# Attention prologue: a six-slot staging ring for the value stores, the first head pair loaded in two column halves, and score units started one value tile earlier

A Trainium2 kernel in raw Bass, reviewed for correctness before it was run.

## The reference

~~~python
import numpy as np
import jax
import jax.numpy as jnp
def _softmax(x, axis=-1):
    return jax.nn.softmax(x, axis=axis)
def _gelu(x):
    return jax.nn.gelu(x, approximate=True)
def _silu(x):
    return jax.nn.silu(x)
def _sigmoid(x):
    return jax.nn.sigmoid(x)
def _layernorm(x, axis=-1, eps=1e-05):
    m = jnp.mean(x, axis=axis, keepdims=True)
    v = jnp.var(x, axis=axis, keepdims=True)
    return (x - m) / jnp.sqrt(v + eps)
def _scatter_add(tgt, idx, src, axis=0):
    return tgt.at[idx].add(src)
def _segment_sum(src, seg, n):
    return jax.ops.segment_sum(src, seg, n)
kernel_name = 'mk_prb_d1_jaxref_r4_515a58'
def setup_inputs(seed: int=0):
    np.random.seed(seed)
    _w = jnp.asarray
    def _L0_attn_setup():
        import jax, jax.numpy as jnp
        import numpy as np
        E2M1_GRID = jnp.array([0.0, 0.5, 1.0, 1.5, 2.0, 3.0, 4.0, 6.0], dtype=jnp.float32)
        E2M1_MIDS = (E2M1_GRID[1:] + E2M1_GRID[:-1]) / 2.0
        FP4_MAX = 6.0
        FP8_E4M3_MAX = 448.0
        def nvfp4_quant_dequant(w):
            O, I = w.shape
            w16 = w.reshape(O, I // 128, 8, 16)
            amax128 = jnp.max(jnp.abs(w16), axis=(-2, -1))
            outer = amax128 / (FP4_MAX * FP8_E4M3_MAX)
            outer = jnp.where(outer > 0, outer, 1.0)
            amax16 = jnp.max(jnp.abs(w16), axis=-1)
            inner = amax16 / FP4_MAX / outer[..., None]
            inner = inner.astype(jnp.float8_e4m3fn).astype(jnp.float32)
            scale = outer[..., None] * inner
            safe = jnp.where(scale > 0, scale, 1.0)[..., None]
            code = w16 / safe
            a = jnp.abs(code)
            idx = jnp.searchsorted(E2M1_MIDS, a)
            q = E2M1_GRID[idx] * jnp.sign(code)
            return (q * scale[..., None]).reshape(O, I)
        key = jax.random.key(seed)
        k0, k1, k2 = jax.random.split(key, 3)
        B, S, H = (2, 512, 512)
        hidden_states = jax.random.normal(k0, (B, S, H), dtype=jnp.float32)
        w_qkv = jax.random.normal(k1, (3 * H, H), dtype=jnp.float32) * 0.023
        w_o = jax.random.normal(k2, (H, H), dtype=jnp.float32) * 0.023
        w_qkv = nvfp4_quant_dequant(w_qkv)
        w_o = nvfp4_quant_dequant(w_o)
        return {'hidden_states': hidden_states, 'w_qkv': w_qkv, 'w_o': w_o}
    _L0_attn_in = _L0_attn_setup()
    def _L0_ffn_setup():
        import jax, jax.numpy as jnp
        import numpy as np
        BLOCK_SIZE = 32
        HIDDEN_SIZE = 512
        MLP_DIM = 4096
        NVFP4_LUT = jnp.array([0.0, 0.5, 1.0, 1.5, 2.0, 3.0, 4.0, 6.0, 0.0, -0.5, -1.0, -1.5, -2.0, -3.0, -4.0, -6.0], dtype=jnp.float32)
        def dequant_nvfp4(W_packed, scales, block=BLOCK_SIZE):
            N = W_packed.shape[0]
            low = W_packed & 15
            high = W_packed >> 4 & 15
            idx = jnp.stack([low, high], axis=-1).reshape(N, -1)
            vals = NVFP4_LUT[idx]
            K = vals.shape[1]
            vals = vals.reshape(N, K // block, block) * scales[:, :, None]
            return vals.reshape(N, K)
        key = jax.random.key(seed)
        ks = jax.random.split(key, 7)
        x = jax.random.normal(ks[0], (4, 32, HIDDEN_SIZE), dtype=jnp.float32)
        gate_W_packed = jax.random.randint(ks[1], (MLP_DIM, HIDDEN_SIZE // 2), 0, 64, dtype=jnp.int32)
        gate_scales = jax.random.uniform(ks[2], (MLP_DIM, HIDDEN_SIZE // BLOCK_SIZE), dtype=jnp.float32) * 0.1 + 0.001
        up_W_packed = jax.random.randint(ks[3], (MLP_DIM, HIDDEN_SIZE // 2), 0, 64, dtype=jnp.int32)
        up_scales = jax.random.uniform(ks[4], (MLP_DIM, HIDDEN_SIZE // BLOCK_SIZE), dtype=jnp.float32) * 0.1 + 0.001
        down_W_packed = jax.random.randint(ks[5], (HIDDEN_SIZE, MLP_DIM // 2), 0, 64, dtype=jnp.int32)
        down_scales = jax.random.uniform(ks[6], (HIDDEN_SIZE, MLP_DIM // BLOCK_SIZE), dtype=jnp.float32) * 0.1 + 0.001
        return {'x': x, 'gate_W_packed': gate_W_packed, 'gate_scales': gate_scales, 'up_W_packed': up_W_packed, 'up_scales': up_scales, 'down_W_packed': down_W_packed, 'down_scales': down_scales}
    _L0_ffn_in = _L0_ffn_setup()
    _d = {'L0_attn_hidden_states': _L0_attn_in['hidden_states'], 'L0_attn_w_qkv': _L0_attn_in['w_qkv'], 'L0_attn_w_o': _L0_attn_in['w_o'], 'L0_ffn_gate_W_packed': _L0_ffn_in['gate_W_packed'], 'L0_ffn_gate_scales': _L0_ffn_in['gate_scales'], 'L0_ffn_up_W_packed': _L0_ffn_in['up_W_packed'], 'L0_ffn_up_scales': _L0_ffn_in['up_scales'], 'L0_ffn_down_W_packed': _L0_ffn_in['down_W_packed'], 'L0_ffn_down_scales': _L0_ffn_in['down_scales']}
    _x0 = _d['L0_attn_hidden_states']
    _d['L0_attn_hidden_states'] = jax.random.normal(jax.random.fold_in(jax.random.key(seed), 1), (1, 2048, 512), dtype=_x0.dtype)
    del _x0
    return _d
def reference(L0_attn_hidden_states, L0_attn_w_qkv, L0_attn_w_o, L0_ffn_gate_W_packed, L0_ffn_gate_scales, L0_ffn_up_W_packed, L0_ffn_up_scales, L0_ffn_down_W_packed, L0_ffn_down_scales):
    def _L0_attn_ref(hidden_states, w_qkv, w_o):
        import jax, jax.numpy as jnp
        import numpy as np
        E2M1_GRID = jnp.array([0.0, 0.5, 1.0, 1.5, 2.0, 3.0, 4.0, 6.0], dtype=jnp.float32)
        E2M1_MIDS = (E2M1_GRID[1:] + E2M1_GRID[:-1]) / 2.0
        FP4_MAX = 6.0
        FP8_E4M3_MAX = 448.0
        def nvfp4_quant_dequant(w):
            O, I = w.shape
            w16 = w.reshape(O, I // 128, 8, 16)
            amax128 = jnp.max(jnp.abs(w16), axis=(-2, -1))
            outer = amax128 / (FP4_MAX * FP8_E4M3_MAX)
            outer = jnp.where(outer > 0, outer, 1.0)
            amax16 = jnp.max(jnp.abs(w16), axis=-1)
            inner = amax16 / FP4_MAX / outer[..., None]
            inner = inner.astype(jnp.float8_e4m3fn).astype(jnp.float32)
            scale = outer[..., None] * inner
            safe = jnp.where(scale > 0, scale, 1.0)[..., None]
            code = w16 / safe
            a = jnp.abs(code)
            idx = jnp.searchsorted(E2M1_MIDS, a)
            q = E2M1_GRID[idx] * jnp.sign(code)
            return (q * scale[..., None]).reshape(O, I)
        B, S, H = hidden_states.shape
        num_heads = 16
        head_dim = H // num_heads
        qkv = jnp.einsum('bsh,oh->bso', hidden_states, w_qkv)
        qkv = qkv.reshape(B, S, 3, num_heads, head_dim)
        qkv = jnp.transpose(qkv, (2, 0, 3, 1, 4))
        q, k, v = (qkv[0], qkv[1], qkv[2])
        scale = 1.0 / jnp.sqrt(jnp.float32(head_dim))
        scores = jnp.einsum('bhqd,bhkd->bhqk', q, k) * scale
        causal = jnp.tril(jnp.ones((S, S), dtype=bool))
        scores = jnp.where(causal, scores, jnp.finfo(scores.dtype).min)
        probs = jax.nn.softmax(scores, axis=-1)
        attn = jnp.einsum('bhqk,bhkd->bhqd', probs, v)
        attn = jnp.transpose(attn, (0, 2, 1, 3)).reshape(B, S, H)
        return jnp.einsum('bsh,oh->bso', attn, w_o)
    def _L0_ffn_ref(x, gate_W_packed, gate_scales, up_W_packed, up_scales, down_W_packed, down_scales):
        import jax, jax.numpy as jnp
        import numpy as np
        BLOCK_SIZE = 32
        HIDDEN_SIZE = 512
        MLP_DIM = 4096
        NVFP4_LUT = jnp.array([0.0, 0.5, 1.0, 1.5, 2.0, 3.0, 4.0, 6.0, 0.0, -0.5, -1.0, -1.5, -2.0, -3.0, -4.0, -6.0], dtype=jnp.float32)
        def dequant_nvfp4(W_packed, scales, block=BLOCK_SIZE):
            N = W_packed.shape[0]
            low = W_packed & 15
            high = W_packed >> 4 & 15
            idx = jnp.stack([low, high], axis=-1).reshape(N, -1)
            vals = NVFP4_LUT[idx]
            K = vals.shape[1]
            vals = vals.reshape(N, K // block, block) * scales[:, :, None]
            return vals.reshape(N, K)
        B, S, H = x.shape
        xt = x.reshape(B * S, H)
        Wg = dequant_nvfp4(gate_W_packed, gate_scales)
        Wu = dequant_nvfp4(up_W_packed, up_scales)
        Wd = dequant_nvfp4(down_W_packed, down_scales)
        gate = jnp.einsum('th,nh->tn', xt, Wg)
        up = jnp.einsum('th,nh->tn', xt, Wu)
        gelu = jnp.tanh(0.7978845608028654 * (gate + 0.044715 * gate ** 3)) * gate * 0.5 + gate * 0.5
        inter = gelu * up
        out = jnp.einsum('tn,hn->th', inter, Wd)
        return out.reshape(B, S, H)
    x = L0_attn_hidden_states
    xn = _layernorm(x, axis=-1)
    x = x + _L0_attn_ref(xn, L0_attn_w_qkv, L0_attn_w_o) + _L0_ffn_ref(xn, L0_ffn_gate_W_packed, L0_ffn_gate_scales, L0_ffn_up_W_packed, L0_ffn_up_scales, L0_ffn_down_W_packed, L0_ffn_down_scales)
    return x
_drawn_inputs = setup_inputs
def setup_inputs(seed=0):
    import zlib
    import numpy as np
    out = dict(_drawn_inputs(seed))
    spreads = {}
    factors = {'L0_attn_w_qkv': 8.0, 'L0_attn_w_o': 8.0}
    for name, (base, spread) in spreads.items():
        noise = np.random.default_rng([zlib.crc32(name.encode()), seed]).standard_normal(out[name].shape)
        drawn = base * np.exp(spread * noise) if base else spread * noise
        out[name] = jnp.asarray(drawn.astype(out[name].dtype))
    for name, factor in factors.items():
        out[name] = (out[name] * factor).astype(out[name].dtype)
    return out
~~~

## The kernel before

This version passed the check below.

Parts that the change does not touch are left out, as marked.

~~~python
import numpy as np
import concourse.bass as bass
from concourse import mybir
from contextlib import ExitStack
F32 = mybir.dt.float32
F32R = mybir.dt.float32r
BF16 = mybir.dt.bfloat16
F16 = mybir.dt.float16
I32 = mybir.dt.int32
ALU = mybir.AluOpType
ACT = mybir.ActivationFunctionType
AX = mybir.AxisListType
P = 128
S = 2048
H = 512
NH = 16
D = H // NH
MLP = 4096
KT = H // P
TT = S // P
W = 512
TC = S // W
EPS = 1e-5
MASKED = -float(2 ** 100)
NO_MAX = -3.0e38
V_FIRST = 2
SCALE = 1.0 / float(np.sqrt(np.float32(D)))
# ... lines 28 to 36 left out
def norm_and_project(nc, x, wqkv_t, qk_scratch, xn_lo_scratch, xn_hi, xn_lo, wv_hi, wv_lo, p_v, v_projected):
    LOADS = 4
    PER = TT // LOADS
    OT = 2 * KT
    UNITS = OT * TC
    SLOTS = 4
    with ExitStack() as ctx:
        def sb(name, shape, dt):
            return ctx.enter_context(nc.sbuf_tensor(name, shape, dt))
        def sem(name):
            return ctx.enter_context(nc.semaphore(name))
# ... lines 48 to 59 left out
        pt = ctx.enter_context(nc.psum_tensor("pt", [P, 2, W], F32))
        pj = ctx.enter_context(nc.psum_tensor("pj", [P, SLOTS, W], F32))
# ... lines 62 to 80 left out
        NORM_BEHIND = 0
        TURN_BEHIND = 3
        V_WEIGHTS_BEHIND = 2 * OT + 1
# ... lines 84 to 86 left out
        W_PARTS = [slice(ot * P, (ot + 1) * P) for ot in range(KT)] + [slice(H, 2 * H), slice(2 * H, 3 * H)]
        KEYS, VALUES = KT, KT + 1
# ... lines 89 to 95 left out
        def _(sp):
# ... lines 97 to 111 left out
            for u in range(UNITS):
# ... lines 113 to 116 left out
                for part, tile in ((0, out_hi), (1, out_lo)):
                    sp.dma_start(qk_scratch[ot // KT, part, rows, tc * W:(tc + 1) * W],
                                 tile[:, u % SLOTS, :].bitcast(F32)).then_inc(stored[u % SLOTS], 16)
                if ot == 0:
                    sp.wait_ge(xn_lo_made, (tc + 1) * PER)
# ... lines 122 to 124 left out
            for s in range(SLOTS):
                sp.wait_ge(stored[s], 32 * (UNITS // SLOTS))
        @block.gpsimd
        def _(pool):
# ... lines 129 to 137 left out
        @block.scalar
        def _(act):
            def root(i):
                act.wait_ge(stats_made, (2 * PER + 1) * (i + 1))
                cols = slice(i * PER, (i + 1) * PER)
                nc.scalar.activation(std[:, cols], var_eps[:, cols], ACT.Sqrt).then_inc(std_made, 1)
            def weights_hi(i):
                act.wait_ge(w_loaded[max(0, i - KT + 1)], 16)
                nc.scalar.activation(w_hi_to(i), w_sb[:, :, W_PARTS[i]], ACT.Copy).then_inc(w_hi_made, 1)
            def tokens_hi(tt):
                act.wait_ge(transposed, tt + 1)
                nc.scalar.activation(xn_hi[:, :, tt * P:(tt + 1) * P],
                                     bank_t(tt).rearrange("p (k t) -> p k t", k=KT),
                                     ACT.Copy).then_inc(xn_hi_made, 1)
            root(0)
            weights_hi(0)
# ... lines 154 to 157 left out
            for u in range(UNITS):
                act.wait_ge(projected, u + 1)
                if u >= SLOTS:
                    act.wait_ge(stored[u % SLOTS], 32 * (u // SLOTS))
                nc.scalar.activation(out_hi[:, u % SLOTS, :], pj[:, u % SLOTS, :], ACT.Copy).then_inc(hi_made, 1)
                tc, ot = divmod(u, OT)
                if ot == NORM_BEHIND and tc + 1 < TC:
# ... lines 165 to 170 left out
        def _(dve):
            def norm(i):
# ... lines 173 to 186 left out
                dve.wait_ge(std_made, i + 1)
                nc.vector.reciprocal(rstd[:, cols], std[:, cols]).then_inc(rstd_made, 1)
            def weights_lo(i):
                dve.wait_ge(w_hi_made, i + 1)
                nc.vector.tensor_tensor(w_lo_to(i), w_sb[:, :, W_PARTS[i]], w_hi_to(i).bitcast(F32),
                                        ALU.subtract).then_inc(w_lo_made, 1)
            def tokens_lo(tt):
                dve.wait_ge(xn_hi_made, tt + 1)
                cols = slice(tt * P, (tt + 1) * P)
                nc.vector.tensor_tensor(xn_lo[:, :, cols], bank_t(tt).rearrange("p (k t) -> p k t", k=KT),
                                        xn_hi[:, :, cols].bitcast(F32), ALU.subtract).then_inc(xn_lo_made, 1)
            norm(0)
            dve.wait_ge(rstd_made, 1)
# ... lines 200 to 219 left out
        def _(pe):
# ... lines 221 to 233 left out
            for u in range(UNITS):
# ... lines 235 to 239 left out
                if u >= SLOTS:
                    pe.wait_ge(lo_made, u - SLOTS + 1)
                o, t = slice(ot * P, (ot + 1) * P), slice(tc * W, (tc + 1) * W)
                for kt in range(KT):
                    last = mm3(nc, pj[:, u % SLOTS, :], w_hi[:, kt, o], w_lo[:, kt, o],
# ... lines 245 to 250 left out
                values(nc, p_v[:, tt, :], tt, xn_hi, xn_lo, wv_hi, wv_lo).then_inc(v_projected, 1)
def attention(nc, qk_scratch, v_scratch, sum_scratch, rsum_scratch, wo_t, wo_sb, attn_t, xn_hi, xn_lo, e_sb, wv_hi, wv_lo, p_v,
              v_projected):
    PAIRS = NH // 2
    PB = 2
    ROWS = 3 * D
    HALF = W // 2
    SUM_BUFS = 6
    GS = 4
    LEAD = 4
    PH = 1
    ST_BUFS = 3
    E_BUFS = 16
    S_BUFS = 4
    UNITS_GROUP = 8
    UNITS_FIRST = (20, 12)
    UNITS_AHEAD = 56
    TURN_LEAD = 1
    STEPS = [(qc, kt, max(0, kt * P - qc * W)) for qc in range(TC) for kt in range(4 * qc + 4)]
    NS = len(STEPS)
    NSTEP = PAIRS * NS
    NG = NSTEP // GS
    PIECES = 2 // PH
    CHUNK_END = {s: STEPS[s][0] for s in range(NS) if s + 1 == NS or STEPS[s + 1][0] != STEPS[s][0]}
    CHUNK_START = [next(s for s in range(NS) if STEPS[s][0] == qc) for qc in range(TC)]
    DIAG = [kt >= 4 * qc for qc, kt, _ in STEPS]
    UNITS = [(a, i, b, min(W, P * (i + 1) - b * W))
             for r in range(TC) for i in range(4 * r, 4 * r + 4) for b in range(r + 1) for a in range(2)]
    NU = len(UNITS)
    UNITS_TO = [sum(1 for a, i, b, w in UNITS if i < 4 * r + 4) for r in range(TC)]
    NUNIT = PAIRS * NU
    MASKED_UNITS = [n for n in range(NUNIT) if UNITS[n % NU][2] == UNITS[n % NU][1] // 4]
    BEHIND_V = {v: 4 if v == 6 else 5 for v in range(6, TT - 1)}
    FIRST_V = sum(BEHIND_V.values())
    FIRST = FIRST_V + LEAD * 2
    unit_end, done = [], FIRST
    for k in range(NG):
        done = min(NUNIT, max(done + UNITS_GROUP, min(done + UNITS_FIRST[min(k, 1)], UNITS_GROUP * (k + 1) + UNITS_AHEAD)))
        unit_end.append(done)
    def units_of(k):
        return list(range(unit_end[k - 1] if k else FIRST, unit_end[k]))
    BATCHES = {k: [] for k in range(-1, NG)}
    TURNS = {k: [] for k in range(-1, NG)}
    for p in range(PAIRS):
        for r in range(TC):
            last = p * NU + UNITS_TO[r]
            BATCHES[-1 if last <= FIRST else next(k for k in range(NG) if unit_end[k] >= last)].append((p, r))
            wanted = (p * NS + CHUNK_START[r] - LEAD) // GS
            TURNS[max(-1, -1 if p == 0 and r < 2 else wanted - TURN_LEAD)].append((p, r))
    turn_index = {}
    for k in range(-1, NG):
        for t in TURNS[k]:
            turn_index[t] = len(turn_index)
    ring = list(range(FIRST_V)) + TURNS[-1] + list(range(FIRST_V, FIRST))
    for k in range(NG):
        units = units_of(k)
        ring += units[:7 * len(units) // 8] + TURNS[k] + units[7 * len(units) // 8:]
    slot = {what: n for n, what in enumerate(ring)}
    ADDS, first_sum, sum_group, made, added_to = [], [], [], {}, []
    by_pool = by_vector = 0
    for k in range(NG):
# ... lines 312 to 314 left out
        else:
            ADDS.append([(2 * j + a, a, 2 * j + 1, 2 * j) for j in range(2) for a in range(2)])
        first_sum.append(len(sum_group))
        sum_group += [k] * (2 if diag else 4)
        for i, (m, a, _, _) in enumerate(ADDS[k]):
            vector = not units_of(k) and (a == 1 if diag else m >= 2)
            by_vector += vector
            by_pool += not vector
            made[k, i] = (vector, by_vector if vector else by_pool)
        added_to.append((by_pool, by_vector))
    def used_up(g, a):
        k, j = divmod(g, GS)
        return made[k, max(n for n, (_, b, y, x) in enumerate(ADDS[k]) if b == a and j in (x, y))]
    def piece(x):
        return x // PIECES, range(2) if PH == 2 else (x % 2,)
    with ExitStack() as ctx:
        def sb(name, shape, dt):
            return ctx.enter_context(nc.sbuf_tensor(name, shape, dt))
        def sem(name):
            return ctx.enter_context(nc.semaphore(name))
        q_stack = [[sb(f"q_stack{i}{a}", [P, S], F32R) for a in range(2)] for i in range(PB)]
        k_stack = [[sb(f"k_stack{i}{a}", [P, S], F32R) for a in range(2)] for i in range(PB)]
        v_stack = [sb(f"v_stack{i}", [P, TT, 2, D], F32) for i in range(PB)]
        e_sb = e_sb[:, :].rearrange("p (b w) -> p b w", w=W)
        e_sum = sb("e_sum", [P, SUM_BUFS, W], F32)
        ones = sb("ones", [P, D], F32)
        o_sb = sb("o_sb", [P, 2, 2, HALF], F32)
        rsum_rows = sb("rsum_rows", [P, S], F32)
        compact = sb("compact", [P, 2 * S // P], F32)
        rcompact = sb("rcompact", [P, 2 * S // P], F32)
        max_part = sb("max_part", [P, 2, TT, TC], F32)
        row_max = sb("row_max", [P, 2, TT], F32)
        rest1 = sb("rest1", [P, 2, TT], F32)
        rest2 = sb("rest2", [P, 2, TT], F32)
        max_cols = sb("max_cols", [P, TT, 2, D], BF16)
        ident = sb("ident_bf", [P, P], BF16)
        mask_k = sb("mask_k", [P, P], BF16)
        score_mask = sb("score_mask", [P, W], F32)
        recip = sb("recip", [P, W], F32)
        masked_scores = recip[:, :].bitcast(BF16).rearrange("p (b w) -> p b w", b=2)
        p_st3 = ctx.enter_context(nc.psum_tensor("p_st3", [P, W], F32))
        p_s = ctx.enter_context(nc.psum_tensor("p_s", [P, S_BUFS, W], F32))
        p_o = ctx.enter_context(nc.psum_tensor("p_o", [P, 2, HALF], F32))
        v_out = sem("v_out")
        v_stored = [sem(f"v_stored{i}") for i in range(2)]
        v_placed = [sem(f"v_placed{i}") for i in range(PB)]
        consts = sem("consts")
        filled = sem("filled")
        o_cleared = sem("o_cleared")
        qk_loaded = [[sem(f"qk_loaded{i}{a}") for a in range(2)] for i in range(PB)]
        v_loaded = [sem(f"v_loaded{i}") for i in range(PB)]
        scored = sem("scored")
        maxed = sem("maxed")
        row_maxed = sem("row_maxed")
        split_step = sem("split_step")
        max_split = sem("max_split")
        max_turned = sem("max_turned")
        max_rows = sem("max_rows")
        st_ready = sem("st_ready")
        exp_done = sem("exp_done")
        pool_summed = sem("pool_summed")
        vector_summed = sem("vector_summed")
        rows_done = sem("rows_done")
# ... lines 378 to 389 left out
        NC = 5
        NF = 2 * 2 * PB
        def bank_st(x):
            return p_v[:, x % ST_BUFS, :] if x % ST_BUFS < V_FIRST else p_st3[:, :]
        def exps_for(k, i):
            _, a, y, _ = ADDS[k][i]
            return (GS * k + y) * PIECES + a + 1
        def needs(k, i):
            m, a, _, x = ADDS[k][i]
            n = first_sum[k] + m
            if x is None:
                return 0, made[k, i - 2][1]
            return (sum_group[n - SUM_BUFS] + 1 if n >= SUM_BUFS else 0), 0
        def operands(k, i):
            m, a, y, x = ADDS[k][i]
            n, g = first_sum[k] + m, GS * k + y
            q0 = STEPS[g % NS][2]
            new = e_sb[:, (g * PIECES + a) % E_BUFS, 0:W - q0]
            if x is None:
                here = e_sum[:, n % SUM_BUFS, q0 - P:W - P]
                return here, here, new
            skip = q0 - STEPS[(GS * k + x) % NS][2]
            return e_sum[:, n % SUM_BUFS, 0:W - q0], e_sb[:, ((GS * k + x) * PIECES + a) % E_BUFS, skip:skip + W - q0], new
        def pooled_to(k, i):
            return max(count for j in range(i + 1) for vector, count in [made[k, j]] if not vector)
        def attn_rows(p, a, qc):
            cols = slice((p // 2) * S + qc * W, (p // 2) * S + (qc + 1) * W)
            return attn_t[(2 * (p % 2) + a) * D:(2 * (p % 2) + a + 1) * D, cols]
        def load_head(sp, p, a):
            rows = slice((2 * p + a) * D, (2 * p + a + 1) * D)
            for strip, (q_part, k_part) in enumerate(((0, 0), (0, 1), (1, 0))):
                to = slice(strip * D, (strip + 1) * D)
                sp.dma_start(q_stack[p % PB][a][to, :].bitcast(F32),
                             qk_scratch[0, q_part, rows, :]).then_inc(qk_loaded[p % PB][a], 16)
                sp.dma_start(k_stack[p % PB][a][to, :].bitcast(F32),
                             qk_scratch[1, k_part, rows, :]).then_inc(qk_loaded[p % PB][a], 16)
        def load_v(sp, p):
            sp.dma_start(v_stack[p % PB][:, :, :, :],
                         v_scratch[:, 2 * p:2 * p + 2, :].rearrange("(t p) h d -> p t h d", p=P)
                         ).then_inc(v_loaded[p % PB], 16)
        @block.sync
        def _(sp):
            load_head(sp, 0, 0)
            for v in range(TT):
                if v == 1:
                    load_head(sp, 0, 1)
                if v in (9, 11):
                    load_head(sp, 1, v // 11)
                sp.wait_ge(v_out, v + 1)
                sp.dma_start(v_scratch[v * P:(v + 1) * P, :, :],
                             o_sb[:, v % 2, :, :].rearrange("p b (h d) -> p (b h) d", d=D)).then_inc(v_stored[v % 2], 16)
            sp.dma_start(wo_sb[:, :, :], wo_t.rearrange("(k p) o -> p k o", p=P)).then_inc(wo_loaded, 16)
            def store_chunk(p, qc):
                c = p * TC + qc
                sp.wait_ge(o_copied, c + 1)
                for a in range(2):
                    for h in range(2):
                        rows = (2 * a + h) * D
                        sp.dma_start(attn_rows(p, a, qc)[:, h * HALF:(h + 1) * HALF],
                                     o_sb[rows:rows + D, c % 2, 0, :]).then_inc(o_stored[c % 2], 16)
                        first = qc * W + h * HALF
                        sp.dma_start(sum_scratch[2 * p + a:2 * p + a + 1, first:first + HALF],
                                     o_sb[rows:rows + 1, c % 2, 1, :]).then_inc(o_stored[c % 2], 16)
            def load_sums(p):
                for stored in o_stored:
                    sp.wait_ge(stored, 128 * (p + 1) * (TC // 2))
                if p:
                    sp.wait_ge(sums_inverted, p)
                sp.dma_start(compact[:, :], sum_scratch[2 * p:2 * p + 2, :].rearrange("h (a b) -> (h a) b", b=2 * S // P)
                             ).then_inc(sums_loaded, 16)
            def load_reciprocals(p):
                sp.wait_ge(sums_inverted, p + 1)
                sp.dma_start(rsum_scratch[2 * p:2 * p + 2, :].rearrange("h (a b) -> (h a) b", b=2 * S // P),
                             rcompact[:, :]).then_inc(rsums_out, 16)
                sp.wait_ge(rsums_out, 16 * (p + 1))
                if p >= 2:
                    sp.wait_ge(normalised, TC * (p - 1))
                for a in range(2):
                    rows = (2 * (p % 2) + a) * D
                    sp.dma_start(rsum_rows[rows:rows + D, :],
                                 rsum_scratch[2 * p + a, :].partition_broadcast(D)).then_inc(rows_loaded, 16)
            for p in range(PAIRS):
                if 0 < p < PAIRS - 1:
                    sp.wait_ge(st_ready, p * NS * PIECES)
                    for a in range(2):
                        load_head(sp, p + 1, a)
                    sp.wait_ge(pv_done, p * NS)
                    for stored in v_stored:
                        sp.wait_ge(stored, 16 * (TT // 2))
                    load_v(sp, p + 1)
                if p > 0:
                    store_chunk(p - 1, TC - 1)
                    load_sums(p - 1)
                if p < PAIRS - 1:
                    store_chunk(p, 0)
                if p > 0:
                    load_reciprocals(p - 1)
                if p < PAIRS - 1:
                    for qc in range(1, TC - 1):
                        store_chunk(p, qc)
            sp.wait_ge(wo_loaded, 16)
        @block.gpsimd
        def _(pool):
            nc.gpsimd.memset(ident[:, :], 0.0).then_inc(consts, 1)
            nc.gpsimd.memset(score_mask[:, :], 0.0).then_inc(consts, 1)
            nc.gpsimd.memset(mask_k[:, :], 0.0).then_inc(consts, 1)
            nc.gpsimd.memset(max_cols[:, :, :, :], 0.0).then_inc(consts, 1)
# ... lines 497 to 505 left out
            n = 0
            for i in range(PB):
                for k in k_stack[i]:
                    nc.gpsimd.memset(k[ROWS:P, :].bitcast(F32), 0.0).then_inc(filled, 1)
                    pool.wait_ge(filled, n + 1)
# ... lines 511 to 513 left out
            def sum_steps(k, part, before):
                if k < 0 or k >= NG:
                    return
                for i in range(len(ADDS[k]))[part]:
                    vector, count = made[k, i]
                    if not vector:
# ... lines 520 to 547 left out
            def normalise(p, qc, before, summed_before):
                rows = slice(2 * (p % 2) * D, (2 * (p % 2) + 2) * D)
                here = attn_t[rows, (p // 2) * S + qc * W:(p // 2) * S + (qc + 1) * W]
                pool.wait_ge(rows_loaded, 32 * (p + 1))
                pool.wait_ge(max_split, before)
                pool.wait_ge(pool_summed, summed_before)
                if p * TC + qc:
                    pool.wait_ge(normalised, p * TC + qc)
                nc.gpsimd.tensor_tensor(here, here, rsum_rows[rows, qc * W:(qc + 1) * W],
                                        ALU.mult).then_inc(normalised, 1)
            splits = products = 0
            for k in range(-1, NG):
                sum_steps(k, slice(2, None), products)
                if k >= 0:
                    sum_steps(k + 1, slice(0, 2), products)
                for p, r in BATCHES[k]:
                    split(p, r, products)
                    splits += 1
                if k < 0:
                    sum_steps(k + 1, slice(0, 2), products)
                p, s = divmod(GS * k, NS)
                if p > 0 and s in (12, 16, 24, 28):
                    normalise(p - 1, products % TC, splits, pooled_to(k + 1, 1) if k + 1 < NG else added_to[k][0])
                    products += 1
        @block.scalar
        def _(act):
            def max_row(p, r):
                act.wait_ge(max_turned, turn_index[p, r] + 1)
                for a in range(2):
                    nc.scalar.activation(q_stack[p % PB][a][ROWS:P, r * W:(r + 1) * W],
                                         p_s[(2 + a) * D:(3 + a) * D, slot[p, r] % S_BUFS, :],
                                         ACT.Copy).then_inc(max_rows, 1)
            def exps(x):
                g, heads = piece(x)
                if g >= NSTEP:
                    return
                w = W - STEPS[g % NS][2]
                act.wait_ge(st_ready, x + 1)
                if x >= E_BUFS:
                    old = piece(x - E_BUFS)[0]
                    act.wait_ge(pv_done, old + 1)
                    vector, count = used_up(old, (x - E_BUFS) % PIECES)
                    act.wait_ge(vector_summed if vector else pool_summed, count)
                    if STEPS[old % NS][1] == 4 * STEPS[old % NS][0]:
                        act.wait_ge(rows_done, old // GS + 1)
                nc.scalar.activation(e_sb[:, x % E_BUFS, 0:w], bank_st(x)[:, 0:w], ACT.Exp,
                                     scale=SCALE).then_inc(exp_done, 1)
            def copy_out(p, qc):
                c = p * TC + qc
                act.wait_ge(rows_done, (p * NS + CHUNK_START[qc]) // GS + qc + 1)
                if c < 2:
                    act.wait_ge(v_stored[c], 16 * (TT // 2))
                elif p == PAIRS - 1 and qc == 2:
                    act.wait_ge(divided, 4)
                else:
                    act.wait_ge(o_stored[c % 2], 128 * (c // 2))
                nc.scalar.activation(o_sb[:, c % 2, :, :], p_o[:, :, :], ACT.Copy).then_inc(o_copied, 1)
            def copy_out_before(k):
                p, s = divmod(GS * k - 1, NS)
                if k > 0 and s in CHUNK_END:
                    copy_out(p, CHUNK_END[s])
            def value_out(v):
                act.wait_ge(v_projected, v + 1)
                if v >= 2:
                    act.wait_ge(v_stored[v % 2], 16 * (v // 2))
                nc.scalar.activation(o_sb[:, v % 2, :, :].rearrange("p b w -> p (b w)"), bank_st(v), ACT.Copy).then_inc(v_out, 1)
                for i in range(PB):
                    nc.scalar.activation(v_stack[i][:, v, :, :],
                                         bank_st(v)[:, 2 * i * D:2 * (i + 1) * D].rearrange("p (a d) -> p a d", a=2),
                                         ACT.Copy).then_inc(v_placed[i], 1)
            for v in range(TT - 1):
                value_out(v)
            for t in TURNS[-1]:
                max_row(*t)
            value_out(TT - 1)
            for x in range(LEAD * PIECES):
                exps(x)
            for k in range(NG):
                x = (GS * k + LEAD) * PIECES
                for n in range(3):
                    exps(x + n)
                copy_out_before(k)
                for n in range(3, GS * PIECES):
                    exps(x + n)
# ... lines 632 to 634 left out
        def _(dve):
# ... lines 636 to 650 left out
            def join_parts(p, r):
                tiles = slice(4 * r, 4 * r + 4)
                dve.wait_ge(maxed, p * NU + UNITS_TO[r])
                if p:
                    dve.wait_ge(max_split, (p - 1) * TC + r + 1)
# ... lines 656 to 661 left out
            def divide(qc):
# ... lines 663 to 674 left out
                for a in range(2):
                    for h in range(2):
                        rows = slice((2 * a + h) * D, (2 * a + h + 1) * D)
                        nc.vector.tensor_tensor(attn_rows(p, a, qc)[:, h * HALF:(h + 1) * HALF], o[rows, 0, :],
                                                recip[rows, 0:HALF], ALU.mult).then_inc(divided, 1)
            def sum_steps(k):
                for i in range(len(ADDS[k])):
                    vector, count = made[k, i]
                    if vector:
# ... lines 684 to 690 left out
            for n in range(FIRST):
                unit_max(n)
                for p, r in BATCHES[-1]:
                    if n + 1 == UNITS_TO[r]:
                        join_parts(p, r)
            for k in range(NG):
                p, s = divmod(GS * k, NS)
                if p and s == 8:
                    invert_sums(p - 1)
                units = units_of(k)
                for n in units:
                    unit_max(n)
                    for p_, r in BATCHES[k]:
                        if n + 1 == p_ * NU + UNITS_TO[r]:
                            join_parts(p_, r)
                sum_steps(k)
                if p == PAIRS - 1 and s in (20, 24, 28):
                    divide({20: 0, 24: 1, 28: 2}[s])
            divide(TC - 1)
        @block.tensor
        def _(pe):
            def bank_free(n):
                before = ring[n - S_BUFS] if n >= S_BUFS else None
                if before in turn_index:
                    pe.wait_ge(max_rows, 2 * turn_index[before] + 2)
                elif before is not None:
                    pe.wait_ge(maxed, before + 1)
            def scores(n):
                p, u = divmod(n, NU)
                a, i, b, w = UNITS[u]
                if u < 2:
                    pe.wait_ge(qk_loaded[p % PB][a], 96 * (p // PB + 1))
                bank_free(slot[n])
                nc.tensor.matmul(p_s[:, slot[n] % S_BUFS, 0:w], q_stack[p % PB][a][0:ROWS, i * P:(i + 1) * P],
                                 k_stack[p % PB][a][0:ROWS, b * W:b * W + w], start=True, stop=True
                                 ).then_inc(scored, 1)
            def turn_max(p, r):
                n = slot[p, r]
                pe.wait_ge(max_split, p * TC + r + 1)
                bank_free(n)
                for t in range(W // P):
                    last = nc.tensor.matmul(p_s[2 * D:P, n % S_BUFS, t * P:(t + 1) * P],
                                            max_cols[:, 4 * r + t, :, :].rearrange("p a d -> p (a d)"), ident[:, :],
                                            start=True, stop=True)
                last.then_inc(max_turned, 1)
            def scores_t(x):
                g, (a,) = piece(x)
                if g >= NSTEP:
                    return
                p, s = divmod(g, NS)
# ... lines 741 to 745 left out
                else:
                    pe.wait_ge(v_placed[1], TT)
                last = nc.tensor.matmul(bank_st(x)[:, 0:W - q0], k_stack[p % PB][a][:, kt * P:(kt + 1) * P],
                                        q_stack[p % PB][a][:, qc * W + q0:(qc + 1) * W], start=True,
                                        stop=not DIAG[s])
                if not DIAG[s]:
                    last.then_inc(st_ready, 1)
            def mask_t(x):
                if piece(x)[0] < NSTEP:
                    nc.tensor.matmul(bank_st(x)[:, 0:P], ident[:, :], mask_k[:, :], start=False,
                                     stop=True).then_inc(st_ready, 1)
            def product_v(g):
                p, s = divmod(g, NS)
                qc, kt, q0 = STEPS[s]
                if s == 0 and p < PB:
                    pe.wait_ge(v_placed[p], TT)
                elif s == 0:
                    pe.wait_ge(v_loaded[p % PB], 16 * (p // PB))
                if kt == 0 and p * TC + qc:
                    pe.wait_ge(o_copied, p * TC + qc)
                pe.wait_ge(exp_done, (g + 1) * PIECES)
                for h in range(2):
                    first, end = max(q0, h * HALF), (h + 1) * HALF
                    for a in range(2):
                        if first < end:
                            last = nc.tensor.matmul(p_o[(2 * a + h) * D:(2 * a + h + 1) * D, 0, first - h * HALF:],
                                                    v_stack[p % PB][:, kt, a, :],
                                                    e_sb[:, (g * PIECES + a) % E_BUFS, first - q0:end - q0],
                                                    start=kt == 0, stop=False)
# ... lines 775 to 799 left out
            for v in range(V_FIRST, TT):
# ... lines 801 to 804 left out
                if v >= ST_BUFS:
                    pe.wait_ge(v_placed[1], v - ST_BUFS + 1)
                values(nc, bank_st(v), v, xn_hi, xn_lo, wv_hi, wv_lo).then_inc(v_projected, 1)
                for _ in range(BEHIND_V.get(v, 0)):
                    scores(n)
# ... lines 810 to 847 left out
def project_and_feed_forward(nc, x_t, xn_lo_scratch, gate_p, up_p, gate_up_s, down_p, down_s, xn_hi, xn_lo, wo_sb,
                             acc, out_t):
    CN = 2 * P
    CHUNKS = MLP // CN
    PAIR = 2
    ROUND = PAIR * TC
    NB = 8
    REP = P // NB
    GELU_A = 0.044715
    GELU_B = 0.7978845608028654
    CODE_SCALE = float(2 ** 14)
    with ExitStack() as ctx:
        acc = acc[:, :].rearrange("p (k t) -> p k t", k=KT)
        def sb(name, shape, dt):
            return ctx.enter_context(nc.sbuf_tensor(name, shape, dt))
        def sem(name):
            return ctx.enter_context(nc.semaphore(name))
# ... lines 865 to 878 left out
        p_gate = ctx.enter_context(nc.psum_tensor("p_gate", [P, 2, W], F32))
        p_up = ctx.enter_context(nc.psum_tensor("p_up", [P, 2, W], F32))
        p_out = ctx.enter_context(nc.psum_tensor("p_out", [P, KT, W], F32))
# ... lines 882 to 908 left out
        def load_chunk(sp, c, par):
            cols = bass.ds(c * CN, CN)
            for m, pk in enumerate((gate_p, up_p)):
                sp.dma_start(packed[par][:, m, :].rearrange("p (k n) -> p k n", k=2),
                             pk[:, cols].rearrange("(k p) n -> p k n", p=P)).then_inc(loaded[par], 16)
            sp.dma_start(packed[par][:, 2, :], down_p[bass.ds(c * P, P), :]).then_inc(loaded[par], 16)
            for b in range(NB):
                rows = slice(b * REP, (b + 1) * REP)
                sp.dma_start(scales[par][rows, :, :].rearrange("p m (k n) -> p m k n", k=2),
                             gate_up_s[:, :, b, cols].partition_broadcast(REP)).then_inc(loaded[par], 16)
                sp.dma_start(down_scales[par][rows, :], down_s[bass.ds(c * NB + b, 1), :].rearrange("a h -> (a h)")
                             .partition_broadcast(REP)).then_inc(loaded[par], 16)
        LOADED = 16 * (3 + 2 * NB)
# ... lines 922 to 962 left out
        @block.scalar
        def _(act):
            def hi_weights(c, par, m, first=False):
                act.wait_ge(unpacked, 7 * (3 * c + m + 1))
                if not first:
                    act.wait_ge(*((up_done, (c - 1) * TC + 1) if m < 2 else (down_done, (c - 1) * TC + 2)))
                nc.scalar.activation(w_hi[par][:, m, :, :], weight[:, :, :], ACT.Copy,
                                     scale=CODE_SCALE).then_inc(weight_hi, 1)
            def gate_copies(n, parts):
                act.wait_ge(gelu_done, n + 1)
                for h in range(parts):
                    act.wait_ge(gate_done, n + 1 + h)
                    nc.scalar.activation(part_of(gate, h, parts), part_of(p_gate, h, parts), ACT.Copy).then_inc(gate_out, 1)
                    nc.scalar.activation(part_of(poly, h, parts), part_of(p_gate, h, parts), ACT.Square).then_inc(gate_out, 1)
            def tanh_and_hi(n, buf, parts):
                act.wait_ge(i_lo_done, n + 1)
                for h in range(parts):
                    act.wait_ge(poly_done, 2 * n + 2 + 2 * h)
                    nc.scalar.activation(part_of(inter, h, parts), part_of(poly, h, parts), ACT.Tanh,
                                         scale=GELU_B).then_inc(tanh_done, 1)
                act.wait_ge(down_done, n + 1)
                for h in range(parts):
                    act.wait_ge(inter_done, n + 2 + h)
                    nc.scalar.activation(part_of(i_hi[:, buf, :, :], h, parts), part_of(inter, h, parts),
                                         ACT.Copy).then_inc(i_hi_done, 1)
            def body(i, j, final, no_weights, parts):
                if not final:
# ... lines 990 to 996 left out
            for m in range(3):
                hi_weights(0, 0, m, first=True)
            act.wait_ge(wo_added, 2 * TC)
            gate_copies(0, 1)
            tanh_and_hi(0, 0, 1)
# ... lines 1002 to 1156 left out
def layer(nc, x, x_t, wqkv_t, wo_t, gate_p, up_p, gate_up_s, down_p, down_s, out_t):
    qk_scratch = nc.dram_tensor("qk_scratch", (2, 2, H, S), F32).ap()
    v_scratch = nc.dram_tensor("v_scratch", (S, NH, D), F32).ap()
    sum_scratch = nc.dram_tensor("sum_scratch", (NH, S), F32).ap()
    rsum_scratch = nc.dram_tensor("rsum_scratch", (NH, S), F32).ap()
    xn_lo_scratch = nc.dram_tensor("xn_lo_scratch", (P, KT, S), F32).ap()
    with (nc.sbuf_tensor("xn_hi", [P, KT, S], F32R) as xn_hi, ExitStack() as ctx_wo):
        xn_lo_at = nc.sbuf_base
        xn_lo = ctx_wo.enter_context(nc.sbuf_tensor("xn_lo", [P, KT, S], F32R))
        acc_at = nc.sbuf_base
        acc = ctx_wo.enter_context(nc.sbuf_tensor("acc", [P, KT * S], F32))
# ... lines 1168 to 1170 left out
        with nc.psum_tensor("p_v", [P, V_FIRST, W], F32) as p_v, nc.semaphore("v_projected") as v_projected:
            norm_and_project(nc, x, wqkv_t, qk_scratch, xn_lo_scratch, xn_hi, xn_lo, wv_hi, wv_lo, p_v, v_projected)
            wo_sb = ctx_wo.enter_context(nc.sbuf_tensor("wo_sb", [P, KT, H], F32))
# ... lines 1174 to 1177 left out
def kernel(**inputs):
# ... lines 1179 to 1200 left out
    for name, v in laid.items():
        v = _np.ascontiguousarray(v)
        arrays[f"in_{name}"] = v
        args.append(nc.dram_tensor(f"in_{name}", v.shape, _mybir.dt.from_np(v.dtype), kind="ExternalInput").ap())
    args.append(nc.dram_tensor("out_t", (H, S), _mybir.dt.float32, kind="ExternalOutput").ap())
# ... lines 1206 to 1209 left out
~~~

## The change

The change shortens the start of the attention phase. The value tiles are staged through six slots instead of two, with the idle `rsum_rows` tile lending four and `o_sb` two, so ScalarE seldom waits for a store. The first pair's query and key stacks arrive in two halves of 1024 columns. The units of the first two chunks can therefore start once the first halves have landed, and five units now follow every value tile from tile 5 to tile 14.

~~~diff
--- before.py
+++ after.py
@@ -265,8 +265,10 @@
     UNITS_GROUP = 8
     UNITS_FIRST = (20, 12)
     UNITS_AHEAD = 56
     TURN_LEAD = 1
+    V_SLOTS = 6
+    FIRST_COLS = S // 2
     STEPS = [(qc, kt, max(0, kt * P - qc * W)) for qc in range(TC) for kt in range(4 * qc + 4)]
     NS = len(STEPS)
     NSTEP = PAIRS * NS
     NG = NSTEP // GS
@@ -279,9 +281,9 @@
     NU = len(UNITS)
     UNITS_TO = [sum(1 for a, i, b, w in UNITS if i < 4 * r + 4) for r in range(TC)]
     NUNIT = PAIRS * NU
     MASKED_UNITS = [n for n in range(NUNIT) if UNITS[n % NU][2] == UNITS[n % NU][1] // 4]
-    BEHIND_V = {v: 4 if v == 6 else 5 for v in range(6, TT - 1)}
+    BEHIND_V = {v: 5 for v in range(5, TT - 1)}
     FIRST_V = sum(BEHIND_V.values())
     FIRST = FIRST_V + LEAD * 2
     unit_end, done = [], FIRST
     for k in range(NG):
@@ -355,9 +357,9 @@
         p_st3 = ctx.enter_context(nc.psum_tensor("p_st3", [P, W], F32))
         p_s = ctx.enter_context(nc.psum_tensor("p_s", [P, S_BUFS, W], F32))
         p_o = ctx.enter_context(nc.psum_tensor("p_o", [P, 2, HALF], F32))
         v_out = sem("v_out")
-        v_stored = [sem(f"v_stored{i}") for i in range(2)]
+        v_stored = [sem(f"v_stored{i}") for i in range(V_SLOTS)]
         v_placed = [sem(f"v_placed{i}") for i in range(PB)]
         consts = sem("consts")
         filled = sem("filled")
         o_cleared = sem("o_cleared")
@@ -411,34 +413,44 @@
             skip = q0 - STEPS[(GS * k + x) % NS][2]
             return e_sum[:, n % SUM_BUFS, 0:W - q0], e_sb[:, ((GS * k + x) * PIECES + a) % E_BUFS, skip:skip + W - q0], new
         def pooled_to(k, i):
             return max(count for j in range(i + 1) for vector, count in [made[k, j]] if not vector)
+        def v_slot(v):
+            slot_v = v % V_SLOTS
+            return rsum_rows[:, slot_v * W:(slot_v + 1) * W] if slot_v < TC else \
+                o_sb[:, slot_v - TC, :, :].rearrange("p b w -> p (b w)")
+        def v_stores(slot_v):
+            return 16 * len(range(slot_v, TT, V_SLOTS))
+        def head_loads(p):
+            return 96 * (p // PB + 1) + (96 if p % PB == 0 else 0)
         def attn_rows(p, a, qc):
             cols = slice((p // 2) * S + qc * W, (p // 2) * S + (qc + 1) * W)
             return attn_t[(2 * (p % 2) + a) * D:(2 * (p % 2) + a + 1) * D, cols]
-        def load_head(sp, p, a):
+        def load_head(sp, p, a, cols=slice(0, S)):
             rows = slice((2 * p + a) * D, (2 * p + a + 1) * D)
             for strip, (q_part, k_part) in enumerate(((0, 0), (0, 1), (1, 0))):
                 to = slice(strip * D, (strip + 1) * D)
-                sp.dma_start(q_stack[p % PB][a][to, :].bitcast(F32),
-                             qk_scratch[0, q_part, rows, :]).then_inc(qk_loaded[p % PB][a], 16)
-                sp.dma_start(k_stack[p % PB][a][to, :].bitcast(F32),
-                             qk_scratch[1, k_part, rows, :]).then_inc(qk_loaded[p % PB][a], 16)
+                sp.dma_start(q_stack[p % PB][a][to, cols].bitcast(F32),
+                             qk_scratch[0, q_part, rows, cols]).then_inc(qk_loaded[p % PB][a], 16)
+                sp.dma_start(k_stack[p % PB][a][to, cols].bitcast(F32),
+                             qk_scratch[1, k_part, rows, cols]).then_inc(qk_loaded[p % PB][a], 16)
         def load_v(sp, p):
             sp.dma_start(v_stack[p % PB][:, :, :, :],
                          v_scratch[:, 2 * p:2 * p + 2, :].rearrange("(t p) h d -> p t h d", p=P)
                          ).then_inc(v_loaded[p % PB], 16)
         @block.sync
         def _(sp):
-            load_head(sp, 0, 0)
+            for a in range(2):
+                load_head(sp, 0, a, slice(0, FIRST_COLS))
             for v in range(TT):
-                if v == 1:
-                    load_head(sp, 0, 1)
+                if v == 2:
+                    for a in range(2):
+                        load_head(sp, 0, a, slice(FIRST_COLS, S))
                 if v in (9, 11):
                     load_head(sp, 1, v // 11)
                 sp.wait_ge(v_out, v + 1)
                 sp.dma_start(v_scratch[v * P:(v + 1) * P, :, :],
-                             o_sb[:, v % 2, :, :].rearrange("p b (h d) -> p (b h) d", d=D)).then_inc(v_stored[v % 2], 16)
+                             v_slot(v).rearrange("p (h d) -> p h d", d=D)).then_inc(v_stored[v % V_SLOTS], 16)
             sp.dma_start(wo_sb[:, :, :], wo_t.rearrange("(k p) o -> p k o", p=P)).then_inc(wo_loaded, 16)
             def store_chunk(p, qc):
                 c = p * TC + qc
                 sp.wait_ge(o_copied, c + 1)
@@ -473,10 +485,10 @@
                     sp.wait_ge(st_ready, p * NS * PIECES)
                     for a in range(2):
                         load_head(sp, p + 1, a)
                     sp.wait_ge(pv_done, p * NS)
-                    for stored in v_stored:
-                        sp.wait_ge(stored, 16 * (TT // 2))
+                    for slot_v in range(V_SLOTS):
+                        sp.wait_ge(v_stored[slot_v], v_stores(slot_v))
                     load_v(sp, p + 1)
                 if p > 0:
                     store_chunk(p - 1, TC - 1)
                     load_sums(p - 1)
@@ -595,9 +607,9 @@
             def copy_out(p, qc):
                 c = p * TC + qc
                 act.wait_ge(rows_done, (p * NS + CHUNK_START[qc]) // GS + qc + 1)
                 if c < 2:
-                    act.wait_ge(v_stored[c], 16 * (TT // 2))
+                    act.wait_ge(v_stored[TC + c], v_stores(TC + c))
                 elif p == PAIRS - 1 and qc == 2:
                     act.wait_ge(divided, 4)
                 else:
                     act.wait_ge(o_stored[c % 2], 128 * (c // 2))
@@ -607,11 +619,11 @@
                 if k > 0 and s in CHUNK_END:
                     copy_out(p, CHUNK_END[s])
             def value_out(v):
                 act.wait_ge(v_projected, v + 1)
-                if v >= 2:
-                    act.wait_ge(v_stored[v % 2], 16 * (v // 2))
-                nc.scalar.activation(o_sb[:, v % 2, :, :].rearrange("p b w -> p (b w)"), bank_st(v), ACT.Copy).then_inc(v_out, 1)
+                if v >= V_SLOTS:
+                    act.wait_ge(v_stored[v % V_SLOTS], 16 * (v // V_SLOTS))
+                nc.scalar.activation(v_slot(v), bank_st(v), ACT.Copy).then_inc(v_out, 1)
                 for i in range(PB):
                     nc.scalar.activation(v_stack[i][:, v, :, :],
                                          bank_st(v)[:, 2 * i * D:2 * (i + 1) * D].rearrange("p (a d) -> p a d", a=2),
                                          ACT.Copy).then_inc(v_placed[i], 1)
@@ -718,9 +730,11 @@
             def scores(n):
                 p, u = divmod(n, NU)
                 a, i, b, w = UNITS[u]
                 if u < 2:
-                    pe.wait_ge(qk_loaded[p % PB][a], 96 * (p // PB + 1))
+                    pe.wait_ge(qk_loaded[p % PB][a], head_loads(p) if p else 96)
+                elif p == 0 and UNITS_TO[FIRST_COLS // W - 1] <= u < UNITS_TO[FIRST_COLS // W - 1] + 2:
+                    pe.wait_ge(qk_loaded[p][a], head_loads(p))
                 bank_free(slot[n])
                 nc.tensor.matmul(p_s[:, slot[n] % S_BUFS, 0:w], q_stack[p % PB][a][0:ROWS, i * P:(i + 1) * P],
                                  k_stack[p % PB][a][0:ROWS, b * W:b * W + w], start=True, stop=True
                                  ).then_inc(scored, 1)
~~~

## The check

The check is the build for the chip, then a run in the instruction-level simulator with its race detector on. The run must end, and the outputs must be finite and agree with the reference within bounds. The ways it can end:

A. it passes
B. a data race: two accesses to the same memory (SBUF, PSUM or DRAM) that nothing orders, a PSUM bank conflict among them
C. a semaphore race: a wait that different increments can meet, or an increment or clear that is not ordered with a wait and can change what the wait sees
D. deadlock or hang: instructions wait on each other for ever, whether the build finds the cycle, the simulator stops, or the run times out
E. NaN or inf turns up in an output or on the way
F. wrong values: finite, but they differ from the reference by more than the check allows
G. a read of memory that was never written or still holds another tile's data, or an access out of bounds
H. the build refuses the kernel: no space, an operand or instruction that the hardware rules do not allow, or a check of the builder such as low-precision accumulation
I. the chip stops the program with an error

## The review, before the run

**Value staging ring.** Slots 0–3 are columns of `rsum_rows` and slots 4–5 are `o_sb`.
- `value_out(v)` waits for `16 * (v // V_SLOTS)` on the slot's own semaphore. The store of `v` waits for `v_out >= v + 1`. At most one store per slot is outstanding, so these counts are unambiguous.
- `v_stores` gives 48 for slots 0–3 (three tiles each) and 32 for slots 4–5 (tiles 4, 10 and 5, 11). That is 16 stores in all.
- `copy_out` for `c < 2` waits on `v_stored[TC + c]`, which is the slot held in `o_sb[:, c]`. Safe.
- `rsum_rows` is next written by `load_reciprocals(0)`, in SP's iteration `p == 1`. In that iteration SP has already waited for all six `v_stored` counts before `load_v`. Safe.
- Shapes match: a slot is [128, 512], and the store views it as [128, 16, 32].

**Unit schedule.** `FIRST_V` goes from 44 to 50 and `FIRST` from 52 to 58.
- `unit_end[k]` becomes 66 + 8k, capped at 640, where it was 64 + 8k.
- Every batch end is a multiple of 8, so each batch stays in the same group. `TURNS` does not depend on `FIRST`.
- Group 72 keeps six units, so the `vector` choice in `ADDS` does not move.
- The initial turns sit at ring places 50 and 51. `bank_free` looks its predecessor up in `ring`, so bank reuse follows. `join_parts` triggers on the unit number.
- Unit 80(p+1) is now in group 10p+2. Its load is gated on `st_ready >= p * NS * PIECES`, already met by then. No cycle found.

**Column coverage.** Units 0–23 use i ≤ 7 and b ≤ 1, hence columns below 1024. Units 24 and 25 carry the second wait, one for each `a`. `head_loads` gives 192 for pair 0, 288 for pair 2 and 96 for pair 1, which equals the DMAs issued. Totals are right.

**Least trusted: `qk_loaded[0][a]` at its first threshold.** Each head now receives twelve DMAs on one semaphore: six for the first half (96) and six for the second (another 96).
- PE's first wait is `head_loads(p) if p else 96`, and it stands for "the first half has landed".
- SP issues the second half at `if v == 2:`. By then it has waited only for `v_out >= 2`, which says ScalarE copied two value tiles. It says nothing about the first loads.
- SP never waits on `qk_loaded`, and no PE wait on it precedes the second issue. PE reaches that wait only after `values` for v = 5.
- All twelve increments may therefore be in flight when PE waits for 96. Five first-half DMAs and one second-half DMA also make 96, and one strip of `q_stack` or `k_stack` would then be unwritten or half written.

The Trainium skill's "DMA: Bandwidth & Descriptors" says completion is not FIFO per issuing engine, and that DMAs in flight on a shared semaphore can fill each other's count. Issue order on SP therefore does not rescue it.

Before the change each head had one group of six DMAs and the wait was for all six. Later pairs are gated by `st_ready`, after PE has passed the earlier wait. Other visible code keeps such counts apart: one `v_stored` per slot. The 192 wait is sound because it needs all twelve.

In the simulated timing the first halves probably land long before v = 5, so values would likely be right. A detector that asks which increments can meet a wait should object to the 96. A separate semaphore for the second half would close it, as would an SP wait for 96 on each head before the second issue.

**Build and numerics.** Four more semaphores and no new tiles. The arithmetic and the matmul operands are unchanged.

Chances: A 14%, B 9%, C 68%, D 4%, E 1%, F 1%, G 2%, H 1%, I 0%.

Forecast: C

## The result

The version failed with a semaphore race.

~~~text
SemaphoreRace: PE (I-8215) waits for semaphore $142 qk_loaded00 >= 96, which can be met by SP (I-1118) (incremented it to 16), SP (I-1119) (incremented it to 32), SP (I-1120) (incremented it to 48), SP (I-1121) (incremented it to 64), SP (I-1122) (incremented it to 80), SP (I-1123) (incremented it to 96) and also by SP (I-1122) (incremented it to 80), SP (I-1123) (incremented it to 96), SP (I-1134) (incremented it to 112), SP (I-1135) (incremented it to 128), SP (I-1136) (incremented it to 144), SP (I-1137) (incremented it to 160): on hardware the wait may pass after either.
~~~

## The repair

A later version passed the same check. Against the failing version:

~~~diff
--- before.py
+++ after.py
@@ -275,18 +275,19 @@
     PIECES = 2 // PH
     CHUNK_END = {s: STEPS[s][0] for s in range(NS) if s + 1 == NS or STEPS[s + 1][0] != STEPS[s][0]}
     CHUNK_START = [next(s for s in range(NS) if STEPS[s][0] == qc) for qc in range(TC)]
     DIAG = [kt >= 4 * qc for qc, kt, _ in STEPS]
     UNITS = [(a, i, b, min(W, P * (i + 1) - b * W))
              for r in range(TC) for i in range(4 * r, 4 * r + 4) for b in range(r + 1) for a in range(2)]
     NU = len(UNITS)
     UNITS_TO = [sum(1 for a, i, b, w in UNITS if i < 4 * r + 4) for r in range(TC)]
     NUNIT = PAIRS * NU
+    SECOND = UNITS_TO[FIRST_COLS // W - 1]
     MASKED_UNITS = [n for n in range(NUNIT) if UNITS[n % NU][2] == UNITS[n % NU][1] // 4]
     BEHIND_V = {v: 5 for v in range(5, TT - 1)}
     FIRST_V = sum(BEHIND_V.values())
     FIRST = FIRST_V + LEAD * 2
     unit_end, done = [], FIRST
     for k in range(NG):
         done = min(NUNIT, max(done + UNITS_GROUP, min(done + UNITS_FIRST[min(k, 1)], UNITS_GROUP * (k + 1) + UNITS_AHEAD)))
         unit_end.append(done)
     def units_of(k):
@@ -358,18 +359,19 @@
         p_s = ctx.enter_context(nc.psum_tensor("p_s", [P, S_BUFS, W], F32))
         p_o = ctx.enter_context(nc.psum_tensor("p_o", [P, 2, HALF], F32))
         v_out = sem("v_out")
         v_stored = [sem(f"v_stored{i}") for i in range(V_SLOTS)]
         v_placed = [sem(f"v_placed{i}") for i in range(PB)]
         consts = sem("consts")
         filled = sem("filled")
         o_cleared = sem("o_cleared")
         qk_loaded = [[sem(f"qk_loaded{i}{a}") for a in range(2)] for i in range(PB)]
+        first_loaded = [sem(f"first_loaded{a}") for a in range(2)]
         v_loaded = [sem(f"v_loaded{i}") for i in range(PB)]
         scored = sem("scored")
         maxed = sem("maxed")
         row_maxed = sem("row_maxed")
         split_step = sem("split_step")
         max_split = sem("max_split")
         max_turned = sem("max_turned")
         max_rows = sem("max_rows")
         st_ready = sem("st_ready")
@@ -414,39 +416,38 @@
             return e_sum[:, n % SUM_BUFS, 0:W - q0], e_sb[:, ((GS * k + x) * PIECES + a) % E_BUFS, skip:skip + W - q0], new
         def pooled_to(k, i):
             return max(count for j in range(i + 1) for vector, count in [made[k, j]] if not vector)
         def v_slot(v):
             slot_v = v % V_SLOTS
             return rsum_rows[:, slot_v * W:(slot_v + 1) * W] if slot_v < TC else \
                 o_sb[:, slot_v - TC, :, :].rearrange("p b w -> p (b w)")
         def v_stores(slot_v):
             return 16 * len(range(slot_v, TT, V_SLOTS))
-        def head_loads(p):
-            return 96 * (p // PB + 1) + (96 if p % PB == 0 else 0)
         def attn_rows(p, a, qc):
             cols = slice((p // 2) * S + qc * W, (p // 2) * S + (qc + 1) * W)
             return attn_t[(2 * (p % 2) + a) * D:(2 * (p % 2) + a + 1) * D, cols]
-        def load_head(sp, p, a, cols=slice(0, S)):
+        def load_head(sp, p, a, cols=slice(0, S), loaded=None):
+            loaded = loaded or qk_loaded[p % PB][a]
             rows = slice((2 * p + a) * D, (2 * p + a + 1) * D)
             for strip, (q_part, k_part) in enumerate(((0, 0), (0, 1), (1, 0))):
                 to = slice(strip * D, (strip + 1) * D)
                 sp.dma_start(q_stack[p % PB][a][to, cols].bitcast(F32),
-                             qk_scratch[0, q_part, rows, cols]).then_inc(qk_loaded[p % PB][a], 16)
+                             qk_scratch[0, q_part, rows, cols]).then_inc(loaded, 16)
                 sp.dma_start(k_stack[p % PB][a][to, cols].bitcast(F32),
-                             qk_scratch[1, k_part, rows, cols]).then_inc(qk_loaded[p % PB][a], 16)
+                             qk_scratch[1, k_part, rows, cols]).then_inc(loaded, 16)
         def load_v(sp, p):
             sp.dma_start(v_stack[p % PB][:, :, :, :],
                          v_scratch[:, 2 * p:2 * p + 2, :].rearrange("(t p) h d -> p t h d", p=P)
                          ).then_inc(v_loaded[p % PB], 16)
         @block.sync
         def _(sp):
             for a in range(2):
-                load_head(sp, 0, a, slice(0, FIRST_COLS))
+                load_head(sp, 0, a, slice(0, FIRST_COLS), first_loaded[a])
             for v in range(TT):
                 if v == 2:
                     for a in range(2):
                         load_head(sp, 0, a, slice(FIRST_COLS, S))
                 if v in (9, 11):
                     load_head(sp, 1, v // 11)
                 sp.wait_ge(v_out, v + 1)
                 sp.dma_start(v_scratch[v * P:(v + 1) * P, :, :],
                              v_slot(v).rearrange("p (h d) -> p h d", d=D)).then_inc(v_stored[v % V_SLOTS], 16)
@@ -724,22 +725,22 @@
             def bank_free(n):
                 before = ring[n - S_BUFS] if n >= S_BUFS else None
                 if before in turn_index:
                     pe.wait_ge(max_rows, 2 * turn_index[before] + 2)
                 elif before is not None:
                     pe.wait_ge(maxed, before + 1)
             def scores(n):
                 p, u = divmod(n, NU)
                 a, i, b, w = UNITS[u]
-                if u < 2:
-                    pe.wait_ge(qk_loaded[p % PB][a], head_loads(p) if p else 96)
-                elif p == 0 and UNITS_TO[FIRST_COLS // W - 1] <= u < UNITS_TO[FIRST_COLS // W - 1] + 2:
-                    pe.wait_ge(qk_loaded[p][a], head_loads(p))
+                if p == 0 and u < 2:
+                    pe.wait_ge(first_loaded[a], 96)
+                elif u < 2 if p else u in (SECOND, SECOND + 1):
+                    pe.wait_ge(qk_loaded[p % PB][a], 96 * (p // PB + 1))
                 bank_free(slot[n])
                 nc.tensor.matmul(p_s[:, slot[n] % S_BUFS, 0:w], q_stack[p % PB][a][0:ROWS, i * P:(i + 1) * P],
                                  k_stack[p % PB][a][0:ROWS, b * W:b * W + w], start=True, stop=True
                                  ).then_inc(scored, 1)
             def turn_max(p, r):
                 n = slot[p, r]
                 pe.wait_ge(max_split, p * TC + r + 1)
                 bank_free(n)
                 for t in range(W // P):
~~~

## Which parts matter

Each of these was run through the same check:

- only the part of the repair at lines 284 to 284 (from `MASKED_UNITS = [n for n in range(NUNIT) if UNITS[n % NU][2] == UNITS[n`) of the failing version: failed with a semaphore race, as before
- only the part of the repair at lines 367 to 367 (from `v_loaded = [sem(f"v_loaded{i}") for i in range(PB)]`) of the failing version: failed with a semaphore race, as before
- only the part of the repair at lines 428 to 428 (from `def load_head(sp, p, a, cols=slice(0, S)):`) of the failing version: failed with a semaphore race, as before
- the repair without its part at lines 423 to 424 (from `def head_loads(p):`) of the failing version: passed the check
- the repair without its part at lines 433 to 435 (from `qk_scratch[0, q_part, rows, cols]).then_inc(qk_loaded[p % PB][a], 16)`) of the failing version: deadlocked ("DeadlockException: Deadlock detected! / simulate(): machine quiescent with 56 timeline(s) still parked — deadlock: /   core 0 I-1155: parked on SemWait { wait: SyncWait { sync_type: semaphore, id: 130, ant_name: Some("v_out"), wait_mode: sem_ge_imm, wait_value: Some(7), wait_reg: None }, receive_overhead_ns: 0 }")

## Why

**The fault.** In the failing version `load_head(sp, 0, a, ...)` runs twice for each `a`, and both calls increment `qk_loaded[0][a]`. The first call loads `slice(0, FIRST_COLS)`. The second stands under `if v == 2:` and loads `slice(FIRST_COLS, S)`. Each call issues six DMAs of +16, so each half is worth 96.

PE waits for the first half alone with `pe.wait_ge(qk_loaded[p % PB][a], head_loads(p) if p else 96)`. That wait is sound only if no second-half increment can arrive while a first-half one is missing.

Nothing orders that. Before the second issue SP has waited for `v_out` at 1 and 2, which are counts of ScalarE copies. SP never waits on `qk_loaded`. PE's wait comes behind `values` for v = 5, and by then the second issue is already permitted.

**The message.** On `qk_loaded00` the increments to 16 through 96 are the first six, hence the first half. Those to 112 through 160 are the seventh to tenth, hence second-half DMAs. The second set in the message holds the fifth, sixth and seventh to tenth: six increments, again 96.

In issue order the first four are the q and k loads of strips 0 and 1. If that set met the wait, rows 0–63 of the first 1024 columns could still be in flight. The matmul in `scores` reads `0:ROWS`, which is 96 rows.

**The repair.** First halves now count on `first_loaded[a]`, and PE waits for 96 there. Only six DMAs ever increment that semaphore, so 96 means all six. `qk_loaded[0][a]` then counts second halves and whole later pairs. Its wait returns to `96 * (p // PB + 1)`, placed for pair 0 at units 24 and 25. This cures the fault: the threshold is now the total of its group.

**What the runs of parts show.**
- `SECOND` alone, the `first_loaded` declaration alone, and the new `load_head` signature alone each left the race. None of them changes which semaphore any DMA increments.
- The repair with `head_loads` kept passed, so deleting that helper is tidying.
- The repair without the two `.then_inc(loaded, 16)` lines deadlocked. First halves then still increment `qk_loaded`, and `first_loaded` stays at 0. In PE's code the `scores` calls of trip v = 5 come before `values` for v = 6, so PE stops at `first_loaded[a] >= 96` with six value tiles projected. ScalarE's `value_out(6)` needs `v_projected` at 7. SP's trip v = 6 needs `v_out` at 7, which is the parked wait the message prints. PE's own park is not printed and is inferred from the code.

By the code the working parts are the separate semaphore, the redirected increments with the `loaded` parameter they use, the SP call that passes `first_loaded[a]`, and PE's changed waits. The last two were not run separately. `SECOND` only names an index.

The six-slot value ring and the new `BEHIND_V` are unchanged in the repaired version that passed, so they are not the cause.

**Not settled.** The message names only `qk_loaded00`. The wait on `qk_loaded01` has the same form but was not reported. Whether the 192 wait would have passed was not run. Why the tool chose that particular set is not shown. An SP wait for 96 on each head before the second issue should also work (not run).

## On a chip

It can do harm on a chip: the Trainium skill's "DMA: Bandwidth & Descriptors" reports that two DMAs in flight on one semaphore can fill each other's count, seen on trn2 as stale partitions behind a wait that had passed. By the code the early `scores` matmuls would then read unlanded rows of `q_stack` or `k_stack`. How often that would happen, and how much of it would reach the output, nothing shown tells.

## The review in hindsight

The review was right in letter, wait and cause. The deciding step was to ask what SP had waited for before the second issue: "By then it has waited only for `v_out >= 2`". It then observed that "All twelve increments may therefore be in flight when PE waits for 96." The first remedy it offered, a separate semaphore, is the kind the repair uses, with the first half moved rather than the second.

Its example of five first-half DMAs and one second-half DMA was narrower than the tool's set, which has two and four and leaves four loads unlanded instead of one. The reasoning is the same.

One sentence is loose: "Later pairs are gated by `st_ready`". Pair 1 is loaded under `if v in (9, 11):` without that gate. It is safe because it is the first group on `qk_loaded[1][a]` and the next group there, pair 3, is gated by `st_ready`. The conclusion is not affected.

## What to carry to other kernels

When one load is split into two groups of DMAs, check whether a wait on a partial count can be met by a mixture of both groups. Issue order on one queue does not rescue such a wait; to keep it, the first group must be waited for before the second is issued, or each group needs its own semaphore, and the wait must ask for its group's full count. When increments are moved to a new semaphore, move them together with the wait: the run that kept the old increments deadlocked.
